# A change to a kernel

A Trainium2 kernel in raw Bass for eight cores. Each change is traced through the code before it is run; then its result is given, and at the end why.

## The inputs

From the reference program:

~~~python
kernel_name = 'mk_macaron_d1_jaxref_r8_66164c'
_drawn_inputs = setup_inputs
def setup_inputs(seed: int=0):
    np.random.seed(seed)
    _w = jnp.asarray
    def _L0_attn_setup():
        import jax, jax.numpy as jnp
        import numpy as np
        B, S, E, H, D = (1, 256, 128, 16, 64)
        LAM_INIT = 0.8
        LN_EPS = 1e-05
        key = jax.random.key(seed)
        ks = jax.random.split(key, 6)
        w = 0.02
        return {'X': jax.random.normal(ks[0], (B, S, E), dtype=jnp.float32), 'Wq': jax.random.normal(ks[1], (H, E, 2 * D), dtype=jnp.float32) * w, 'bq': jnp.zeros((H, 2 * D), dtype=jnp.float32), 'Wk': jax.random.normal(ks[2], (H, E, 2 * D), dtype=jnp.float32) * w, 'bk': jnp.zeros((H, 2 * D), dtype=jnp.float32), 'Wv': jax.random.normal(ks[3], (H, E, D), dtype=jnp.float32) * w, 'bv': jnp.zeros((H, D), dtype=jnp.float32), 'Wo': jax.random.normal(ks[4], (H * D, E), dtype=jnp.float32) * w, 'bo': jnp.zeros((E,), dtype=jnp.float32), 'gamma': jnp.ones((E,), dtype=jnp.float32), 'beta': jnp.zeros((E,), dtype=jnp.float32), 'lam': jnp.float32(0.5)}
    _L0_attn_in = _L0_attn_setup()
    def _L0_ffn_setup():
        import jax, jax.numpy as jnp
        import numpy as np
        NUM_EXPERTS = 8
        HIDDEN = 128
        FFN = 512
        BATCH = 2
        SEQ = 256
        key = jax.random.key(seed)
        k_x, k_g, k_u, k_d = jax.random.split(key, 4)
        scale_in = 1.0 / np.sqrt(HIDDEN)
        scale_mid = 1.0 / np.sqrt(FFN)
        return {'hidden_states': jax.random.normal(k_x, (BATCH, SEQ, HIDDEN), dtype=jnp.float32), 'Wg': jax.random.normal(k_g, (NUM_EXPERTS, HIDDEN, FFN), dtype=jnp.float32) * scale_in, 'Wu': jax.random.normal(k_u, (NUM_EXPERTS, HIDDEN, FFN), dtype=jnp.float32) * scale_in, 'Wd': jax.random.normal(k_d, (NUM_EXPERTS, FFN, HIDDEN), dtype=jnp.float32) * scale_mid}
    _L0_ffn_in = _L0_ffn_setup()
    _d = {'L0_attn_X': _L0_attn_in['X'], 'L0_attn_Wq': _L0_attn_in['Wq'], 'L0_attn_bq': _L0_attn_in['bq'], 'L0_attn_Wk': _L0_attn_in['Wk'], 'L0_attn_bk': _L0_attn_in['bk'], 'L0_attn_Wv': _L0_attn_in['Wv'], 'L0_attn_bv': _L0_attn_in['bv'], 'L0_attn_Wo': _L0_attn_in['Wo'], 'L0_attn_bo': _L0_attn_in['bo'], 'L0_attn_gamma': _L0_attn_in['gamma'], 'L0_attn_beta': _L0_attn_in['beta'], 'L0_attn_lam': _L0_attn_in['lam'], 'L0_ffn_Wg': _L0_ffn_in['Wg'], 'L0_ffn_Wu': _L0_ffn_in['Wu'], 'L0_ffn_Wd': _L0_ffn_in['Wd']}
    _x0 = _d['L0_attn_X']
    _d['L0_attn_X'] = jax.random.normal(jax.random.fold_in(jax.random.key(seed), 1), (8, 512, 128), dtype=_x0.dtype)
    del _x0
    return _d
def setup_inputs(seed=0):
    import zlib
    import numpy as np
    out = dict(_drawn_inputs(seed))
    spreads = {'L0_attn_bq': (0.0, 0.8),
     'L0_attn_bk': (0.0, 2.0),
     'L0_attn_bv': (0.0, 0.672),
     'L0_attn_bo': (0.0, 0.27),
     'L0_attn_gamma': (1.0, 0.577),
     'L0_attn_beta': (0.0, 0.605)}
    factors = {'L0_attn_Wq': 8.0, 'L0_attn_Wk': 8.0, 'L0_attn_Wv': 7.524}
    for name, (base, spread) in spreads.items():
        noise = np.random.default_rng([zlib.crc32(name.encode()), seed]).standard_normal(out[name].shape)
        drawn = base * np.exp(spread * noise) if base else spread * noise
        out[name] = jnp.asarray(drawn.astype(out[name].dtype))
    for name, factor in factors.items():
        out[name] = (out[name] * factor).astype(out[name].dtype)
    return out
~~~

## The kernel

This version passes the check below. Parts that the changes do not touch are left out, as marked.

~~~python
from contextlib import ExitStack
import concourse.bass as bass
from concourse import mybir
F32 = mybir.dt.float32
F32R = mybir.dt.float32r
ALU = mybir.AluOpType
ACT = mybir.ActivationFunctionType
AX_X = mybir.AxisListType.X
P = 128
CORES = 8
LN_EPS = 1e-5
FFN_SCALE = 0.5
ATTN_SCALE = 1.0 - 0.8
DMA = 16
def f32(ap):
    return ap.bitcast(F32)
def three_pass(nc, out, w_hi, w_lo, m_hi, m_lo, start, stop, low_ready=None, same_group=False):
    nc.tensor.matmul(out, w_hi, m_hi, start=start, stop=False, skip_group_check=same_group)
    nc.tensor.matmul(out, w_lo, m_hi, start=False, stop=False, skip_group_check=same_group)
    if low_ready is not None:
        nc.tensor.wait_ge(*low_ready)
    return nc.tensor.matmul(out, w_hi, m_lo, start=False, stop=stop, skip_group_check=same_group)
def wait(engine, semaphore, count):
    if count > 0:
        engine.wait_ge(semaphore, count)
class Memory:
    def __init__(self, nc, ctx):
        self.nc, self.ctx = nc, ctx
    def sb(self, name, shape, dt=F32):
        return self.ctx.enter_context(self.nc.sbuf_tensor(name, shape, dt))
    def ps(self, name, shape):
        return self.ctx.enter_context(self.nc.psum_tensor(name, shape, F32))
    def sem(self, name):
        return self.ctx.enter_context(self.nc.semaphore(name))
def macaron(nc, X, Wq, bq, Wk, bk, Wv, bv, Wo, bo, gamma, beta, lam, Wg, Wu, Wd, out):
    with ExitStack() as ctx:
        program(nc, Memory(nc, ctx), ctx, X, Wq, bq, Wk, bk, Wv, bv, Wo, bo, gamma, beta, lam, Wg, Wu, Wd, out)
def program(nc, m, ctx, X, Wq, bq, Wk, bk, Wv, bv, Wo, bo, gamma, beta, lam, Wg, Wu, Wd, out):
    NE, E, F = Wg.shape
    S = X.shape[1]
    J = S // P
    H, _, D2 = Wq.shape
    D = Wv.shape[2]
    FC = F // P
    NC = NE * FC
    PASSES = 2
    PAIRS = H // 2
    QT = J
    SLOTS = H * QT
    SCORE_SCALE = D ** -0.5
    assert D2 == 2 * D == P and E == P and FC == 4 and SCORE_SCALE == 0.125 and H % 4 == 0
    RING = 2
    NH = 5
    KB, HB = 3, 4
    E1, E2 = 5, 4
    HALF_SLOTS = 4
    HALVES = 2
    HALF = J // HALVES
    HS = HALF * P
    ident = m.sb("ident", [P, P])
    x_a, x_b = m.sb("x_a", [P, J, E]), m.sb("x_b", [P, J, E])
    z, z_hi, z_lo = m.sb("z", [P, J, E]), m.sb("z_hi", [P, S], F32R), m.sb("z_lo", [P, S], F32R)
    bn, mv, rstd = m.sb("bn", [P, J, 6]), m.sb("mv", [P, J, 2]), m.sb("rstd", [P, J])
    var_eps, minus_half = m.sb("var_eps", [P, J]), m.sb("minus_half", [P, J])
    turn_T, y = m.sb("turn_T", [P, S]), m.sb("y", [P, J, E])
    act_warm = m.sb("act_warm", [P, 1])
    raw = [m.sb(f"raw_{n}", [P, RING, F]) for n in "gud"]
    w_hi = [m.sb(f"w{n}_hi", [P, RING, F], F32R) for n in "gud"]
    w_lo = [m.sb(f"w{n}_lo", [P, RING, F], F32R) for n in "gud"]
    wqk_hi, wqk_lo = m.sb("wqk_hi", [P, H, 2 * P], F32R), m.sb("wqk_lo", [P, H, 2 * P], F32R)
    wv_hi, wv_lo = m.sb("wv_hi", [P, H, D], F32R), m.sb("wv_lo", [P, H, D], F32R)
    wo_hi, wo_lo = m.sb("wo_hi", [P, PAIRS, E], F32R), m.sb("wo_lo", [P, PAIRS, E], F32R)
    bq_s, bk_s, bo_s = m.sb("bq_s", [P, H]), m.sb("bk_s", [P, H]), m.sb("bo_s", [P, 1])
    bv_s = m.sb("bv_s", [P, PAIRS])
    BIAS_ROWS = 2 * H + PAIRS + 1
    bias_rows = m.sb("bias_rows", [BIAS_ROWS, P])
    z8_hi, z8_lo = m.sb("z8_hi", [P, S], F32R), m.sb("z8_lo", [P, S], F32R)
    raw_lam, minus_lam, one_minus_lam = m.sb("raw_lam", [P, 1]), m.sb("minus_lam", [P, 1]), m.sb("one_minus_lam", [P, 1])
    gamma_b, beta_b = m.sb("gamma_b", [P, 1, E]), m.sb("beta_b", [P, 1, E])
    q_hi, q_lo = m.sb("q_hi", [P, KB, S], F32R), m.sb("q_lo", [P, KB, S], F32R)
    k_hi, k_lo = m.sb("k_hi", [P, KB, S], F32R), m.sb("k_lo", [P, KB, S], F32R)
    v_sb = m.sb("v_sb", [P, J, H, D])
    neg_max, sums, recips = m.sb("neg_max", [P, E1, 2]), m.sb("sums", [P, E1, 2]), m.sb("recips", [P, E1, 2])
    e1, e2 = m.sb("e1", [P, E1, S]), m.sb("e2", [P, E2, S])
    room = m.sb("room", [P, HB * J * S])
    probs_kq = room[:].rearrange("p (n k q) -> p n k q", n=HB, k=J)
    QK, V, O = H * 2 * P, H * D, PAIRS * E
    raw_qk = room[:, 0:QK].rearrange("p (h c) -> p h c", h=H)
    raw_v = room[:, QK:QK + V].rearrange("p (h d) -> p h d", h=H)
    raw_o = room[:, QK + V:QK + V + O].rearrange("p (g e) -> p g e", e=E)
    o_hi, o_lo = m.sb("o_hi", [P, S], F32R), m.sb("o_lo", [P, S], F32R)
    gate, hid = e1[:, 0:2], e1[:, 2:4]
    held = [t[:, n] for t in (k_hi, k_lo, q_hi, q_lo) for n in range(KB)]
    h_hi, h_lo = held[0:NH], held[NH:2 * NH]
    psA = [m.ps(f"psA{i}", [P, 2, S]) for i in range(2)]
    psT, psO, psY, psM = m.ps("psT", [P, J, P]), m.ps("psO", [P, S]), m.ps("psY", [P, S]), m.ps("psM", [P, S])
    psG, psU = [psA[0][:, n] for n in range(2)], [psA[1][:, n] for n in range(2)]
    psD = psY
    psH = [psM[:, 0:HS], psO[:, 0:HS]]
    tiles = [slice(half * HALF, (half + 1) * HALF) for half in range(HALVES)]
    cols = [slice(half * HS, (half + 1) * HS) for half in range(HALVES)]
    ident_done, out_done = m.sem("ident_done"), m.sem("out_done")
    x_in = [m.sem(f"x_in{half}") for half in range(HALVES)]
    loaded = [m.sem(f"loaded{s}") for s in range(RING)]
    first_in = [m.sem(f"first_in{k}") for k in range(3)]
    w_first_pool = m.sem("w_first_pool")
    w_hi_done, w_first, w_split, w_hi_dve = m.sem("w_hi_done"), m.sem("w_first"), m.sem("w_split"), m.sem("w_hi_dve")
    in_bias, in_rows, rows_turned, z8_done = m.sem("in_bias"), m.sem("in_rows"), m.sem("rows_turned"), m.sem("z8_done")
    a_hi_done, a_lo_done, bias_done = m.sem("a_hi_done"), m.sem("a_lo_done"), m.sem("bias_done")
    stats_done, mean_done, var_done, rstd_done = m.sem("stats_done"), m.sem("mean_done"), m.sem("var_done"), m.sem("rstd_done")
    z_done, zT_done, z_hi_done, z_lo_done = m.sem("z_done"), m.sem("zT_done"), m.sem("z_hi_done"), m.sem("z_lo_done")
    g_done, u_done, d_done = m.sem("g_done"), m.sem("u_done"), m.sem("d_done")
    gate_done, hid_done, h_hi_done, h_lo_done = m.sem("gate_done"), m.sem("hid_done"), m.sem("h_hi_done"), m.sem("h_lo_done")
    dT_copied, dT_back, x_done = m.sem("dT_copied"), m.sem("dT_back"), m.sem("x_done")
    m_filled, m_hi, m_read = m.sem("m_filled"), m.sem("m_hi"), m.sem("m_read")
    v_read_act, v_read_dve = m.sem("v_read_act"), m.sem("v_read_dve")
    scores, max_done, exp_done, recip_done = m.sem("scores"), m.sem("max_done"), m.sem("exp_done"), m.sem("recip_done")
    e1_scaled, e2_dve, e2_pool, probs_dve, probs_pool = (
        m.sem(n) for n in ("e1_scaled", "e2_dve", "e2_pool", "probs_dve", "probs_pool"))
    probs_T, copied_act, copied_dve = m.sem("probs_T"), m.sem("copied_act"), m.sem("copied_dve")
    pv_done, o_hi_done, o_lo_done, wo_done = m.sem("pv_done"), m.sem("o_hi_done"), m.sem("o_lo_done"), m.sem("wo_done")
    y_T_done, y_turned, y_scaled, residual_done, x2_done = (
        m.sem(n) for n in ("y_T_done", "y_turned", "y_scaled", "residual_done", "x2_done"))
    NORMS = [("z", 0, 0), ("z", 0, 1), ("z", 1, 0), ("z", 1, 1), ("y", 0, 0), ("y", 0, 1), ("z", 2, 0), ("z", 2, 1)]
    X_v, out_v = X[0].rearrange("(p j) e -> p j e", j=J), out[0].rearrange("(p j) e -> p j e", j=J)
    A_PIECES = [(kind, 4 * n, 4 * n + 4) for n in range(H // 4) for kind in "qk"]
    A_PIECES += [("v", 0, H // 2), ("v", H // 2, H), ("o", 0, PAIRS // 2), ("o", PAIRS // 2, PAIRS)]
    A_STEP = {FC * (2 + n // 2) + 1 + n % 2: piece for n, piece in enumerate(A_PIECES)}
    a_in = [m.sem(f"a_in{n}") for n in range(len(A_PIECES))]
    ROW_LOADS, BIASES = 4, 3
    TURN_ROWS, TAKE_ROWS = 12, 14
    def piece_of(piece):
        kind, first, end = piece
        at = slice(first, end)
        if kind == "v":
            return raw_v[:, at], wv_hi[:, at], wv_lo[:, at]
        if kind == "o":
            return raw_o[:, at], wo_hi[:, at], wo_lo[:, at]
        cols = slice(0, P) if kind == "q" else slice(P, 2 * P)
        return raw_qk[:, at, cols], wqk_hi[:, at, cols], wqk_lo[:, at, cols]
    DOWN = 4
    IDLE_TURNS = [(16, 2, 7), (22, 3, 7), (45, 2, 7)]
    def chunk(w, g):
        return w[:, g // FC % RING, g % FC * P:(g % FC + 1) * P]
    def split_due(f, c):
        e, r = divmod(c, FC)
        u = NE * f + e + 1
        return (u, (0, 1, None, 2)[r]) if c < NC and r != 2 and e > 0 and u < PASSES * NE else None
    def loads(u):
        return 3 * DMA * (u // RING + u % RING)
    def lo_count(u):
        return 3 * u
    FIRST = [("k", 0), ("k", 1), ("q", 0), ("q", 1)]
    FIRST_BANK = [psT[:].rearrange("p k q -> p (k q)"), psA[1][:, 0], psO[:], psM[:]]
    HV = H // 2
    M_AT = {2 * n + 1: ("v", n) for n in range(2 * J)}
    for h in range(H - 2):
        early = {H - 4: (0, 1), H - 3: (-1, 0)}.get(h, (0, 2))
        M_AT[h * QT + early[0]] = ("k", h + 2)
        M_AT[h * QT + early[1]] = ("q", h + 2)
    M_ORDER = FIRST + [M_AT[i] for i in sorted(M_AT)]
    M_HEADS = [use for use in M_ORDER if use[0] != "v"]
    def v_of(bank):
        return bank.rearrange("p (h d) -> p h d", d=D)
    def filled(use):
        return m_filled, M_ORDER.index(use) + 1
    def read(use):
        if use[0] == "v":
            on = on_vector(use)
            return (v_read_dve if on else v_read_act), sum(on_vector(("v", k)) == on for k in range(use[1] + 1))
        return m_read, M_HEADS.index(use) + 1
    V_ON_DVE = (1, 3, 5, 7)
    def on_vector(use):
        return use[1] in V_ON_DVE
    MIX, MIX_V, TURN, COPY, M_READ = 1, 3, 4, 5, 1
    WEIGH = [(13, 13), (15, 13), (17, 14), (19, 14)]
    O_HIGH, O_LOW, O_PROJECT = (20, 15), (21, 16), (22, 17)
    LAST = PAIRS - 1
    ORDER = [(h, qt) for h in range(2 * LAST) for qt in range(QT)] + [(2 * LAST + n, qt) for half in tiles for n in range(2) for qt in range(QT)[half]]
    TURNED_LAST, COPIED_LAST = SLOTS + 1, SLOTS + 2
    HALF_AT = (COPIED_LAST, COPIED_LAST + 1)
    LAST_O_HIGH, LAST_PROJECT, LAST_Y, LAST_TURN = 1, 2, 3, 3
    SPARE_T = SLOTS - HALF_SLOTS
    ATTN_STEPS = HALF_AT[1] + LAST_TURN + 1
    DVE_STEPS = COPIED_LAST + 1
    LATE_U = NE + 1
    LATE_STEP = {20: 0, 24: 1, 28: 2}
    def slot_due(i, lag):
        return i - lag if 0 <= i - lag < SLOTS else None
    def turned_at(i):
        return [s for s in range(SLOTS) if min(s + TURN, TURNED_LAST) == i]
    def copied_at(i):
        return [s for s in range(SLOTS) if min(s + COPY, COPIED_LAST) == i]
    def pair_due(i, lags):
        for g in range(LAST):
            if i == 2 * QT * g + lags[g == LAST - 1]:
                return g
        return None
    def bank_t(i):
        if i >= SPARE_T:
            n, bank = divmod(i - SPARE_T, 2)
            return psA[n][:, bank].rearrange("p (k q) -> p k q", q=P)
        return psT[:]
    def half_due(i, lag):
        return HALF_AT.index(i - lag) if i - lag in HALF_AT else None
    SCALED_V, SCALED_LESS, MIXED_V = (0, 2), (2,), (3,)
    COPIED_V = (SLOTS - 3, SLOTS - 1)
    def scaled_by_vector(i):
        return i == SLOTS - 1 or i % QT in SCALED_V and i % (2 * QT) not in SCALED_LESS
    def copied_by_vector(i):
        return i in COPIED_V
    def mixed_by_vector(i):
        return i % QT in MIXED_V
    def count(which, i):
        return sum(s % QT in which for s in range(i + 1))
    def pool_mixed(i):
        return i + 1 - count(MIXED_V, i)
    def e2_scaled(i):
        by_vector = sum(scaled_by_vector(s) for s in range(i + 1))
        return (e2_dve, by_vector) if scaled_by_vector(i) else (e2_pool, i + 1 - by_vector)
    def mixed(i):
        return (probs_dve, count(MIXED_V, i)) if mixed_by_vector(i) else (probs_pool, pool_mixed(i))
    block = ctx.enter_context(nc.Block())
    @block.sync
    def _(sp):
        def load_use(u):
            s = u % RING
            if u == RING:
                sp.wait_ge(w_first, 2)
                sp.wait_ge(w_first_pool, 1)
            elif u > RING:
                sp.wait_ge(w_split, lo_count(u - RING))
            sp.dma_start(raw[0][:, s], Wg[u % NE]).then_inc(loaded[s], DMA)
            sp.dma_start(raw[1][:, s], Wu[u % NE]).then_inc(loaded[s], DMA)
            sp.dma_start(raw[2][:, s].rearrange("p (c n) -> p c n", c=FC),
                         Wd[u % NE].rearrange("(c p) n -> p c n", p=P)).then_inc(loaded[s], DMA)
        def load_piece(n):
            kind, first, end = A_PIECES[n]
            at = slice(first, end)
            if kind == "v":
                sp.dma_start(raw_v[:, at], Wv[at].rearrange("h e d -> e h d")).then_inc(a_in[n], DMA)
            elif kind == "o":
                sp.dma_start(raw_o[:, at], Wo.rearrange("(g p) e -> p g e", p=P)[:, at]).then_inc(a_in[n], DMA)
            elif kind == "q":
                sp.dma_start(raw_qk[:, at, 0:P], Wq[at].rearrange("h e c -> e h c")).then_inc(a_in[n], DMA)
            else:
                sp.dma_start(raw_qk[:, at, P:2 * P], Wk[at].rearrange("h e c -> e h c")).then_inc(a_in[n], DMA)
        def load_rows():
            sp.dma_start(bias_rows[0:H], bq).then_inc(in_rows, DMA)
            sp.dma_start(bias_rows[H:2 * H], bk).then_inc(in_rows, DMA)
            sp.dma_start(bias_rows[2 * H:2 * H + PAIRS], bv.rearrange("(g n) d -> g (n d)", n=2)).then_inc(in_rows, DMA)
            sp.dma_start(bias_rows[2 * H + PAIRS:BIAS_ROWS], bo.rearrange("(a e) -> a e", a=1)).then_inc(in_rows, DMA)
        def load_biases():
            with nc.allow_non_contiguous_dma("one value for all partitions, once"):
                sp.dma_start(gamma_b[:, 0], gamma.rearrange("(a e) -> a e", a=1).to_broadcast([P, E])).then_inc(in_bias, DMA)
                sp.dma_start(beta_b[:, 0], beta.rearrange("(a e) -> a e", a=1).to_broadcast([P, E])).then_inc(in_bias, DMA)
                sp.dma_start(raw_lam[:], lam.rearrange("(a b) -> a b", a=1).to_broadcast([P, 1])).then_inc(in_bias, DMA)
        def load_x(half):
            sp.dma_start(x_a[:, tiles[half]], X_v[:, tiles[half]]).then_inc(x_in[half], DMA)
# ... lines 260 to 280 left out
    def _(pool):
        def norm_scale(norm):
            n, at = NORMS.index(norm), tiles[norm[2]]
            pool.wait_ge(var_done, n + 1)
            nc.gpsimd.tensor_tensor(rstd[:, at], var_eps[:, at], minus_half[:, at], ALU.pow).then_inc(rstd_done, 1)
        def split_low(u, k):
            if u == LATE_U:
                pool.wait_ge(w_hi_dve, k + 1)
            else:
                pool.wait_ge(w_hi_done, 3 * (u if u < LATE_U else u - 1) + k + 1)
            nc.gpsimd.tensor_tensor(w_lo[k][:, u % RING], raw[k][:, u % RING], f32(w_hi[k][:, u % RING]),
                                    ALU.subtract).then_inc(w_split, 1)
        def split_attention(n, piece):
            source, hi, lo = piece_of(piece)
            pool.wait_ge(a_hi_done, n + 1)
            nc.gpsimd.tensor_tensor(lo, source, f32(hi), ALU.subtract).then_inc(a_lo_done, 1)
        def feed_forward(f):
            for c in range(NC):
                if (due := split_due(f, c)) is not None:
                    split_low(*due)
                if f == 0 and c - 1 in A_STEP:
                    split_attention(A_PIECES.index(A_STEP[c - 1]), A_STEP[c - 1])
        def mix(i):
            r1, r2 = recips[:, i % E1, 0:1], recips[:, i % E1, 1:2]
            pool.wait_ge(recip_done, i + 1)
            if not mixed_by_vector(i):
                nc.gpsimd.tensor_scalar(e1[:, i % E1], e1[:, i % E1], r1, 1.0, ALU.mult, ALU.mult).then_inc(e1_scaled, 1)
            if not scaled_by_vector(i):
                nc.gpsimd.tensor_scalar(e2[:, i % E2], e2[:, i % E2], r2, minus_lam[:], ALU.mult, ALU.mult).then_inc(e2_pool, 1)
            if not mixed_by_vector(i):
                pool.wait_ge(e1_scaled, pool_mixed(i))
                pool.wait_ge(*e2_scaled(i))
                nc.gpsimd.tensor_tensor(e1[:, i % E1], e1[:, i % E1], e2[:, i % E2], ALU.add).then_inc(probs_pool, 1)
        nc.gpsimd.memset(ident[:], 0.0).then_inc(ident_done, 1)
        nc.gpsimd.memset(minus_half[:], -0.5).then_inc(ident_done, 1)
# ... lines 316 to 321 left out
        pool.wait_ge(w_hi_done, 2)
        nc.gpsimd.tensor_tensor(w_lo[1][:, 0], raw[1][:, 0], f32(w_hi[1][:, 0]), ALU.subtract).then_inc(w_first_pool, 1)
        for k in range(3):
            split_low(1, k)
# ... lines 326 to 328 left out
        pool.wait_ge(z_hi_done, 2 * HALVES)
        nc.gpsimd.tensor_scalar(z8_hi[:], f32(z_hi[:]), SCORE_SCALE, 1.0, ALU.mult, ALU.mult).then_inc(z8_done, 1)
        pool.wait_ge(z_lo_done, 2 * HALVES)
        nc.gpsimd.tensor_scalar(z8_lo[:], f32(z_lo[:]), SCORE_SCALE, 1.0, ALU.mult, ALU.mult).then_inc(z8_done, 1)
        for i in range(SLOTS + MIX):
            if (past := slot_due(i, MIX)) is not None:
# ... lines 335 to 341 left out
    def _(dve):
        def norm_stats(norm, part):
# ... lines 344 to 348 left out
            for j in range(J)[at]:
                last = nc.vector.bn_stats(bn[:, j], part(j))
            last.then_inc(stats_done, 1)
            dve.wait_ge(stats_done, n + 1)
            for j in range(J)[at]:
                last = nc.vector.bn_aggr(mv[:, j], bn[:, j])
            last.then_inc(mean_done, 1)
            dve.wait_ge(mean_done, n + 1)
            nc.vector.tensor_scalar(var_eps[:, at], mv[:, at, 1], LN_EPS, None, ALU.add).then_inc(var_done, 1)
        def norm_z(norm, part):
            dve.wait_ge(rstd_done, NORMS.index(norm) + 1)
            for j in range(J)[tiles[norm[2]]]:
                nc.vector.tensor_scalar(z[:, j], part(j), mv[:, j, 0:1], rstd[:, j:j + 1],
                                        ALU.subtract, ALU.mult).then_inc(z_done, 1)
        def low_z(n, half):
            dve.wait_ge(z_hi_done, HALVES * n + half + 1)
            nc.vector.tensor_tensor(z_lo[:, cols[half]], psH[half], f32(z_hi[:, cols[half]]), ALU.subtract).then_inc(z_lo_done, 1)
        def low_first(k):
            dve.wait_ge(w_hi_done, k + 1)
            nc.vector.tensor_tensor(w_lo[k][:, 0], raw[k][:, 0], f32(w_hi[k][:, 0]), ALU.subtract).then_inc(w_first, 1)
        def small_biases():
            dve.wait_ge(in_bias, BIASES * DMA)
            nc.vector.tensor_scalar(minus_lam[:], raw_lam[:], -1.0, None, ALU.mult).then_inc(bias_done, 1)
            nc.vector.tensor_scalar(gamma_b[:], gamma_b[:], ATTN_SCALE, None, ALU.mult).then_inc(bias_done, 1)
            nc.vector.tensor_scalar(one_minus_lam[:], raw_lam[:], -1.0, 1.0, ALU.mult, ALU.add).then_inc(bias_done, 1)
            dve.wait_ge(rows_turned, 1)
            nc.vector.tensor_scalar(bq_s[:], psT[:, 0, 0:H], SCORE_SCALE, None, ALU.mult).then_inc(bias_done, 1)
            nc.vector.tensor_copy(bk_s[:], psT[:, 0, H:2 * H]).then_inc(bias_done, 1)
            nc.vector.tensor_copy(bo_s[:], psT[:, 0, 2 * H + PAIRS:BIAS_ROWS]).then_inc(bias_done, 1)
            dve.wait_ge(bias_done, 6)
            nc.vector.tensor_scalar(bv_s[:], psT[:, 0, 2 * H:2 * H + PAIRS], one_minus_lam[:], None, ALU.mult).then_inc(bias_done, 1)
        def hidden(g):
            wait(dve, h_lo_done, g - 1)
            dve.wait_ge(gate_done, g + 1)
            dve.wait_ge(u_done, g + 1)
            nc.vector.tensor_tensor(hid[:, g % 2], psU[g % 2], gate[:, g % 2], ALU.mult).then_inc(hid_done, 1)
        def low_h(g):
            dve.wait_ge(h_hi_done, g + 1)
            nc.vector.tensor_tensor(h_lo[g % NH], hid[:, g % 2], f32(h_hi[g % NH]), ALU.subtract).then_inc(h_lo_done, 1)
        def feed_forward(f, x_from, x_to):
            for c in range(NC + 1):
                if c < NC:
                    hidden(NC * f + c)
                if c >= 1:
                    low_h(NC * f + c - 1)
                if f == 0 and c == TAKE_ROWS:
                    small_biases()
            for half in range(HALVES):
                at = tiles[half]
                dve.wait_ge(dT_back, HALVES * f + half + 1)
                nc.vector.scalar_tensor_tensor(x_to[:, at], psH[half].rearrange("p (j e) -> p j e", e=E), FFN_SCALE, x_from[:, at],
                                               ALU.mult, ALU.add).then_inc(x_done, 1)
        def low_m(use, psM_=psM[:]):
            kind, k = use
            dve.wait_ge(m_hi, M_HEADS.index(use) + 1)
            hi, lo, bias = (q_hi, q_lo, bq_s) if kind == "q" else (k_hi, k_lo, bk_s)
            nc.vector.scalar_tensor_tensor(lo[:, k % KB], psM_, bias[:, k:k + 1], f32(hi[:, k % KB]), ALU.add, ALU.subtract).then_inc(m_read, 1)
        def copy_v(use):
            half, st = divmod(use[1], J)
            dve.wait_ge(*filled(use))
            nc.vector.tensor_copy(v_sb[:, st, half * HV:(half + 1) * HV], v_of(psM[:])).then_inc(v_read_dve, 1)
        def maximum(i):
            for n in range(2):
                dve.wait_ge(scores, 2 * i + n + 1)
                nc.vector.tensor_reduce(neg_max[:, i % E1, n:n + 1], psA[i % 2][:, n], axis=AX_X, op=ALU.max, negate=True).then_inc(max_done, 1)
        def reciprocals(i):
            dve.wait_ge(exp_done, 2 * i + 2)
            nc.vector.reciprocal(recips[:, i % E1], sums[:, i % E1]).then_inc(recip_done, 1)
            if scaled_by_vector(i):
                dve.wait_ge(recip_done, i + 1)
                nc.vector.tensor_scalar(e2[:, i % E2], e2[:, i % E2], recips[:, i % E1, 1:2], minus_lam[:],
                                        ALU.mult, ALU.mult).then_inc(e2_dve, 1)
        def mix(i):
            dve.wait_ge(*e2_scaled(i))
            nc.vector.scalar_tensor_tensor(e1[:, i % E1], e1[:, i % E1], recips[:, i % E1, 0:1], e2[:, i % E2],
                                           ALU.mult, ALU.add).then_inc(probs_dve, 1)
        def copy_p(i):
            h, qt = ORDER[i]
            wait(dve, pv_done, (h - HB) // 2 + 1)
            dve.wait_ge(probs_T, i + 1)
            nc.vector.tensor_copy(probs_kq[:, h % HB, :, qt * P:(qt + 1) * P], bank_t(i)).then_inc(copied_dve, 1)
        def low_o(g):
            dve.wait_ge(o_hi_done, g + 1)
            nc.vector.scalar_tensor_tensor(o_lo[:], psO[:], bv_s[:, g:g + 1], f32(o_hi[:]), ALU.add, ALU.subtract).then_inc(o_lo_done, 1)
        def low_last_o(half):
            dve.wait_ge(o_hi_done, LAST + half + 1)
            nc.vector.scalar_tensor_tensor(o_lo[:, cols[half]], psH[half], bv_s[:, LAST:LAST + 1], f32(o_hi[:, cols[half]]), ALU.add, ALU.subtract).then_inc(o_lo_done, 1)
        def turned_y(j):
            half, n = divmod(j, HALF)
            return psH[half][:, n * P:(n + 1) * P]
        def output_stats(half):
            dve.wait_ge(y_turned, half + 1)
            norm_stats(("y", 0, half), turned_y)
        def scale_output(half):
            for j in range(J)[tiles[half]]:
                last = nc.vector.scalar_tensor_tensor(y[:, j], turned_y(j), mv[:, j, 0:1], gamma_b[:, 0], ALU.subtract, ALU.mult)
            last.then_inc(y_scaled, 1)
        def output(half):
            dve.wait_ge(rstd_done, NORMS.index(("y", 0, half)) + 1)
            dve.wait_ge(y_scaled, half + 1)
            for j in range(J)[tiles[half]]:
                last = nc.vector.scalar_tensor_tensor(x_a[:, j], y[:, j], rstd[:, j:j + 1], x_a[:, j], ALU.mult, ALU.add)
            last.then_inc(x2_done, 1)
        def attention():
            for half in range(HALVES):
                low_z(1, half)
            for use, bank in zip(FIRST[:-1], FIRST_BANK):
                low_m(use, bank)
            for i in range(DVE_STEPS):
                if i < SLOTS:
                    maximum(i)
                if i == 0:
                    low_m(FIRST[-1], FIRST_BANK[-1])
                if (past := slot_due(i, MIX)) is not None:
                    reciprocals(past)
                past = SLOTS - 1 if i == SLOTS else slot_due(i, MIX_V)
                if past is not None and mixed_by_vector(past) and (past < SLOTS - 1 or i == SLOTS):
                    mix(past)
                if (g := pair_due(i, O_LOW)) is not None:
                    low_o(g)
                if i - M_READ in M_AT:
                    use = M_AT[i - M_READ]
                    if use[0] != "v":
                        low_m(use)
                    elif on_vector(use):
                        copy_v(use)
                for past in copied_at(i):
                    if copied_by_vector(past):
                        copy_p(past)
                if i in LATE_STEP:
                    k = LATE_STEP[i]
                    dve.wait_ge(loaded[LATE_U % RING], loads(LATE_U))
                    nc.vector.tensor_copy(w_hi[k][:, LATE_U % RING], raw[k][:, LATE_U % RING]).then_inc(w_hi_dve, 1)
            nc.vector.scalar_tensor_tensor(x_a[:], beta_b[:].to_broadcast([P, J, E]), ATTN_SCALE, x_b[:],
                                           ALU.mult, ALU.add).then_inc(residual_done, 1)
            low_last_o(0)
            low_last_o(1)
            dve.wait_ge(residual_done, 1)
            output_stats(0)
            scale_output(0)
            output_stats(1)
            output(0)
            dve.wait_ge(x2_done, 1)
            norm_stats(("z", 2, 0), lambda j: x_a[:, j])
            scale_output(1)
            output(1)
            dve.wait_ge(x2_done, 2)
            norm_stats(("z", 2, 1), lambda j: x_a[:, j])
            for half in range(HALVES):
                norm_z(("z", 2, half), lambda j: x_a[:, j])
            for half in range(HALVES):
                low_z(2, half)
        def first_norms(n, x):
            for half in range(HALVES):
                norm_stats(("z", n, half), lambda j: x[:, j])
            for half in range(HALVES):
                norm_z(("z", n, half), lambda j: x[:, j])
# ... lines 506 to 518 left out
    def _(act):
        def split_high(u, k):
            if u == 0:
                act.wait_ge(first_in[k], DMA)
            else:
                act.wait_ge(loaded[u % RING], loads(u))
            wait(act, (g_done, u_done, d_done)[k], FC * (u - RING + 1))
            nc.scalar.activation(w_hi[k][:, u % RING], raw[k][:, u % RING], ACT.Copy).then_inc(w_hi_done, 1)
        def high_attention(n):
            source, hi, _lo = piece_of(A_PIECES[n])
            act.wait_ge(a_in[n], DMA)
            nc.scalar.activation(hi, source, ACT.Copy).then_inc(a_hi_done, 1)
        def high_z(n, half):
            act.wait_ge(zT_done, HALVES * n + half + 1)
            nc.scalar.activation(z_hi[:, cols[half]], psH[half], ACT.Copy).then_inc(z_hi_done, 1)
        def gates(g):
            wait(act, hid_done, g - 1)
            act.wait_ge(g_done, g + 1)
            nc.scalar.activation(gate[:, g % 2], psG[g % 2], ACT.Silu).then_inc(gate_done, 1)
        def high_h(g):
            wait(act, d_done, g - NH + 1)
            act.wait_ge(hid_done, g + 1)
            nc.scalar.activation(h_hi[g % NH], hid[:, g % 2], ACT.Copy).then_inc(h_hi_done, 1)
        def feed_forward(f):
            for c in range(NC + 1):
                if c < NC:
                    gates(NC * f + c)
                if c >= 1:
                    high_h(NC * f + c - 1)
                if (due := split_due(f, c)) is not None:
                    split_high(*due)
                if f == 0 and c in A_STEP:
                    high_attention(A_PIECES.index(A_STEP[c]))
            act.wait_ge(d_done, NC * (f + 1))
            for half in range(HALVES):
                nc.scalar.activation(turn_T[:, cols[half]], psD[:, cols[half]], ACT.Copy).then_inc(dT_copied, 1)
        def high_m(use, psM_=psM[:]):
            kind, k = use
            act.wait_ge(*filled(use))
            wait(act, scores, 2 * QT * (k - KB + 1))
            hi, bias = (q_hi, bq_s) if kind == "q" else (k_hi, bk_s)
            nc.scalar.activation(hi[:, k % KB], psM_, ACT.Identity, bias=bias[:, k:k + 1]).then_inc(m_hi, 1)
        def copy_v(use):
            half, st = divmod(use[1], J)
            act.wait_ge(*filled(use))
            nc.scalar.activation(v_sb[:, st, half * HV:(half + 1) * HV], v_of(psM[:]), ACT.Copy).then_inc(v_read_act, 1)
        def exps(i):
            wait(act, probs_T, i - E1 + 1)
            if i >= E2:
                act.wait_ge(*mixed(i - E2))
            for n, e in enumerate((e1[:, i % E1], e2[:, i % E2])):
                act.wait_ge(max_done, 2 * i + n + 1)
                nc.scalar.activation(e, psA[i % 2][:, n], ACT.Exp, bias=neg_max[:, i % E1, n:n + 1],
                                     accum_out=sums[:, i % E1, n:n + 1]).then_inc(exp_done, 1)
        def copy_p(i):
            h, qt = ORDER[i]
            wait(act, pv_done, (h - HB) // 2 + 1)
            act.wait_ge(probs_T, i + 1)
            nc.scalar.activation(probs_kq[:, h % HB, :, qt * P:(qt + 1) * P], bank_t(i), ACT.Copy).then_inc(copied_act, 1)
        def high_o(g):
            wait(act, wo_done, g)
            act.wait_ge(pv_done, g + 1)
            nc.scalar.activation(o_hi[:], psO[:], ACT.Identity, bias=bv_s[:, g:g + 1]).then_inc(o_hi_done, 1)
        def attention():
            act.wait_ge(bias_done, 7)
            for use, bank in zip(FIRST, FIRST_BANK):
                high_m(use, bank)
            for i in range(ATTN_STEPS):
                if i == COPY:
                    act.wait_ge(a_lo_done, len(A_PIECES))
                for past in copied_at(i):
                    if not copied_by_vector(past):
                        copy_p(past)
                if i - M_READ in M_AT:
                    use = M_AT[i - M_READ]
                    if use[0] != "v":
                        high_m(use)
                    elif not on_vector(use):
                        copy_v(use)
                if i < SLOTS:
                    exps(i)
                if (g := pair_due(i, O_HIGH)) is not None:
                    high_o(g)
                if (half := half_due(i, LAST_O_HIGH)) is not None:
                    act.wait_ge(wo_done, LAST)
                    act.wait_ge(pv_done, LAST + half + 1)
                    nc.scalar.activation(o_hi[:, cols[half]], psH[half], ACT.Identity, bias=bv_s[:, LAST:LAST + 1]).then_inc(o_hi_done, 1)
                if (half := half_due(i, LAST_Y)) is not None:
                    act.wait_ge(wo_done, LAST + half + 1)
                    nc.scalar.activation(turn_T[:, cols[half]], psY[:, cols[half]], ACT.Identity, bias=bo_s[:]).then_inc(y_T_done, 1)
            nc.scalar.activation(act_warm[:], ident[:, 0:1], ACT.Silu)
        act.wait_ge(ident_done, 3)
# ... lines 611 to 626 left out
    def _(pe):
        def keep_clock(turns):
            for _ in range(turns):
                nc.tensor.matmul(psT[:, 0], ident[:], ident[:], start=True, stop=True, is_transpose=True)
        def transpose_z(n):
            if n == 1:
                pe.wait_ge(bias_done, 7)
            for half in range(HALVES):
                keep_clock(IDLE_TURNS[n][half])
                for j in range(HALF):
                    pe.wait_ge(z_done, J * n + half * HALF + j + 1)
                    last = nc.tensor.matmul(psH[half][:, j * P:(j + 1) * P], z[:, half * HALF + j], ident[:], start=True, stop=True,
                                            is_transpose=True)
                last.then_inc(zT_done, 1)
        def gate_up(g, low_ready):
            wait(pe, gate_done, g - 1)
            three_pass(nc, psG[g % 2], chunk(w_hi[0], g), chunk(w_lo[0], g), z_hi[:], z_lo[:], True, True, low_ready).then_inc(g_done, 1)
            if g == 0:
                pe.wait_ge(w_first_pool, 1)
            wait(pe, hid_done, g - 1)
            three_pass(nc, psU[g % 2], chunk(w_hi[1], g), chunk(w_lo[1], g), z_hi[:], z_lo[:], True, True).then_inc(u_done, 1)
        def down(g):
            if g == 0:
                pe.wait_ge(w_first, 2)
            elif g % FC == 0:
                pe.wait_ge(w_split, lo_count(g // FC))
            pe.wait_ge(h_lo_done, g + 1)
            three_pass(nc, psD[:], chunk(w_hi[2], g), chunk(w_lo[2], g), h_hi[g % NH], h_lo[g % NH],
                       g % NC == 0, g % NC == NC - 1).then_inc(d_done, 1)
        def feed_forward(f, n):
            keep_clock(IDLE_TURNS[n][HALVES])
            pe.wait_ge(z_hi_done, HALVES * (n + 1))
            for c in range(NC + DOWN):
# ... lines 660 to 668 left out
                if f == 0 and c == TURN_ROWS:
                    pe.wait_ge(in_rows, ROW_LOADS * DMA)
                    nc.tensor.matmul(psT[:, 0, 0:BIAS_ROWS], bias_rows[:], ident[0:BIAS_ROWS, 0:BIAS_ROWS], start=True, stop=True,
                                     is_transpose=True).then_inc(rows_turned, 1)
            for half in range(HALVES):
                pe.wait_ge(dT_copied, HALVES * f + half + 1)
                turn_back(half).then_inc(dT_back, 1)
        def turn_back(half):
            for j in range(HALF):
                last = nc.tensor.matmul(psH[half][:, j * P:(j + 1) * P], turn_T[:, half * HS + j * P:half * HS + (j + 1) * P], ident[:],
                                        start=True, stop=True, is_transpose=True)
            return last
        def fill_m(use, psM_=psM[:], low_ready=None):
            kind, k = use
            if kind == "v":
                half, st = divmod(k, J)
                at, heads = slice(st * P, (st + 1) * P), slice(half * HV, (half + 1) * HV)
                last = three_pass(nc, psM_, z_hi[:, at], z_lo[:, at], wv_hi[:, heads].rearrange("p h d -> p (h d)"),
                                  wv_lo[:, heads].rearrange("p h d -> p (h d)"), True, True)
            else:
                at = slice(0, P) if kind == "q" else slice(P, 2 * P)
                hi, lo = (z8_hi, z8_lo) if kind == "q" else (z_hi, z_lo)
                last = three_pass(nc, psM_, wqk_hi[:, k, at], wqk_lo[:, k, at], hi[:], lo[:], True, True, low_ready)
            last.then_inc(m_filled, 1)
        def score(i):
            h, qt = ORDER[i]
            at, n = slice(qt * P, (qt + 1) * P), h % KB
            if qt == 0:
                pe.wait_ge(*read(("k", h)))
                pe.wait_ge(*read(("q", h)))
            wait(pe, exp_done, 2 * (i - 1))
            for step, (q, k) in enumerate(((q_hi, k_hi), (q_lo, k_hi), (q_hi, k_lo))):
                for softmax, rows in enumerate((slice(0, D), slice(D, P))):
                    last = nc.tensor.matmul(psA[i % 2][:, softmax], q[rows, n, at], k[rows, n], start=step == 0, stop=step == 2)
                    if step == 2:
                        last.then_inc(scores, 1)
        def wait_copied(slots):
            by_vector = sum(copied_by_vector(s) for s in range(slots))
            wait(pe, copied_dve, by_vector)
            wait(pe, copied_act, slots - by_vector)
        def transpose_p(i):
            if i >= SPARE_T:
                pe.wait_ge(exp_done, 2 * (SLOTS - 1 + (i - SPARE_T) // 2))
            else:
                wait_copied(i)
            pe.wait_ge(*mixed(i))
            for kt in range(J):
                last = nc.tensor.matmul(bank_t(i)[:, kt], e1[:, i % E1, kt * P:(kt + 1) * P], ident[:], start=True, stop=True, is_transpose=True)
            last.then_inc(probs_T, 1)
        def weigh_v(g, kt):
            if kt == 0:
                wait(pe, o_lo_done, g)
                wait_copied(2 * QT * (g + 1))
            for head in range(2):
                h = 2 * g + head
                last = nc.tensor.matmul(psO[head * D:(head + 1) * D], v_sb[:, kt, h], probs_kq[:, h % HB, kt],
                                        start=(kt == 0), stop=(kt == J - 1))
            if kt == J - 1:
                last.then_inc(pv_done, 1)
        def weigh_last(half):
            if half == 0:
                pe.wait_ge(*read(M_ORDER[-1]))
            else:
                pe.wait_ge(o_lo_done, LAST)
            wait_copied(SLOTS - 2 * QT + 2 * HALF * (half + 1))
            for kt in range(J):
                for head in range(2):
                    h = 2 * LAST + head
                    last = nc.tensor.matmul(psH[half][head * D:(head + 1) * D], v_sb[:, kt, h], probs_kq[:, h % HB, kt, cols[half]],
                                            start=(kt == 0), stop=(kt == J - 1))
            last.then_inc(pv_done, 1)
        def project_last(half):
            if half == 1:
                pe.wait_ge(y_T_done, 1)
            pe.wait_ge(o_lo_done, LAST + half + 1)
            three_pass(nc, psY[:, cols[half]], wo_hi[:, LAST], wo_lo[:, LAST], o_hi[:, cols[half]], o_lo[:, cols[half]],
                       False, True, same_group=half == 1).then_inc(wo_done, 1)
        def project_o(g):
            pe.wait_ge(o_lo_done, g + 1)
            three_pass(nc, psY[:], wo_hi[:, g], wo_lo[:, g], o_hi[:], o_lo[:], g == 0, g == PAIRS - 1).then_inc(wo_done, 1)
        def attention():
            pe.wait_ge(a_lo_done, len(A_PIECES))
            keep_clock(IDLE_TURNS[1][HALVES])
            pe.wait_ge(z_hi_done, 2 * HALVES)
            for n, use in enumerate(FIRST):
                if use == ("q", 0):
                    pe.wait_ge(z8_done, 1)
                fill_m(use, FIRST_BANK[n], {("k", 0): (z_lo_done, 2 * HALVES), ("q", 0): (z8_done, 2)}.get(use))
            score(0)
            for i in range(ATTN_STEPS):
                if i + 1 < SLOTS:
                    score(i + 1)
                for past in turned_at(i):
                    transpose_p(past)
                if i in M_AT:
                    pe.wait_ge(*read(M_ORDER[M_ORDER.index(M_AT[i]) - 1]))
                    fill_m(M_AT[i])
                for kt, lag in enumerate(WEIGH):
                    if (g := pair_due(i, lag)) is not None:
                        weigh_v(g, kt)
                if (g := pair_due(i, O_PROJECT)) is not None:
                    project_o(g)
                if i in HALF_AT:
                    weigh_last(HALF_AT.index(i))
                if (half := half_due(i, LAST_TURN)) is not None:
                    pe.wait_ge(y_T_done, half + 1)
                    turn_back(half).then_inc(y_turned, 1)
                if (half := half_due(i, LAST_PROJECT)) is not None:
                    project_last(half)
# ... lines 778 to 784 left out
_INS = ["L0_attn_X", "L0_attn_Wq", "L0_attn_bq", "L0_attn_Wk", "L0_attn_bk", "L0_attn_Wv", "L0_attn_bv", "L0_attn_Wo",
        "L0_attn_bo", "L0_attn_gamma", "L0_attn_beta", "L0_attn_lam", "L0_ffn_Wg", "L0_ffn_Wu", "L0_ffn_Wd"]
def kernel(**inputs):
# ... lines 788 to 793 left out
    for name in _INS:
# ... lines 795 to 799 left out
        args.append(nc.dram_tensor(f"in_{name}_dram", shape, _mybir.dt.from_np(a.dtype), kind="ExternalInput").ap())
    x = arrays.pop("in_L0_attn_X_dram")
    out = nc.dram_tensor("out_0_dram", (1,) + x.shape[1:], _mybir.dt.float32, kind="ExternalOutput").ap()
# ... lines 803 to 806 left out
~~~

## The check

Each version is built for the chip and then run in the instruction-level simulator with its race detector on. The run must end, and the outputs must be finite and agree with the reference within bounds. A version can fail by a data race, a semaphore race, a deadlock, NaN or inf, wrong values, a read of memory that it has not written, or a refusal by the build. The simulator fills memory that was never written with NaN and refuses most reads of bytes that still belong to an earlier tile. The race detector takes semaphore waits and drains, with what follows from them, as order. Queue order serves between TensorE's matmuls and transposes, except in the row-tile case below; on another engine it does not order a compute instruction's write after an earlier compute instruction's read, whatever the distance. It also counts as data races, when nothing orders them, two engines on one PSUM bank and 32-partition quadrant, reads included; two matmuls from different row tiles of one tiling mode into one bank and quadrant; and two Pool instructions in which different Q7 cores both read or both write the same 16 partitions, the cores being counted from each operand's start partition. A wait on an engine's compute instruction covers its earlier compute instructions. Most reads of SBUF or PSUM bytes last written under another tensor's name are refused, padding included.

## Change 1, to the kernel above

~~~diff
--- before.py
+++ after.py
@@ -77,8 +77,8 @@
     z8_hi, z8_lo = m.sb("z8_hi", [P, S], F32R), m.sb("z8_lo", [P, S], F32R)
     raw_lam, minus_lam, one_minus_lam = m.sb("raw_lam", [P, 1]), m.sb("minus_lam", [P, 1]), m.sb("one_minus_lam", [P, 1])
     gamma_b, beta_b = m.sb("gamma_b", [P, 1, E]), m.sb("beta_b", [P, 1, E])
-    q_hi, q_lo = m.sb("q_hi", [P, KB, S], F32R), m.sb("q_lo", [P, KB, S], F32R)
-    k_hi, k_lo = m.sb("k_hi", [P, KB, S], F32R), m.sb("k_lo", [P, KB, S], F32R)
+    h_room = m.sb("h_room", [P, 2 * KB, S], F32R)
+    q_s, k_s = m.sb("q_s", [P, KB, S]), m.sb("k_s", [P, KB, S])
     v_sb = m.sb("v_sb", [P, J, H, D])
     neg_max, sums, recips = m.sb("neg_max", [P, E1, 2]), m.sb("sums", [P, E1, 2]), m.sb("recips", [P, E1, 2])
     e1, e2 = m.sb("e1", [P, E1, S]), m.sb("e2", [P, E2, S])
@@ -90,7 +90,7 @@
     raw_o = room[:, QK + V:QK + V + O].rearrange("p (g e) -> p g e", e=E)
     o_hi, o_lo = m.sb("o_hi", [P, S], F32R), m.sb("o_lo", [P, S], F32R)
     gate, hid = e1[:, 0:2], e1[:, 2:4]
-    held = [t[:, n] for t in (k_hi, k_lo, q_hi, q_lo) for n in range(KB)]
+    held = [h_room[:, n] for n in range(2 * KB)] + [o_hi[:], o_lo[:], z8_hi[:], z8_lo[:]]
     h_hi, h_lo = held[0:NH], held[NH:2 * NH]
     psA = [m.ps(f"psA{i}", [P, 2, S]) for i in range(2)]
     psT, psO, psY, psM = m.ps("psT", [P, J, P]), m.ps("psO", [P, S]), m.ps("psY", [P, S]), m.ps("psM", [P, S])
@@ -112,7 +112,7 @@
     g_done, u_done, d_done = m.sem("g_done"), m.sem("u_done"), m.sem("d_done")
     gate_done, hid_done, h_hi_done, h_lo_done = m.sem("gate_done"), m.sem("hid_done"), m.sem("h_hi_done"), m.sem("h_lo_done")
     dT_copied, dT_back, x_done = m.sem("dT_copied"), m.sem("dT_back"), m.sem("x_done")
-    m_filled, m_hi, m_read = m.sem("m_filled"), m.sem("m_hi"), m.sem("m_read")
+    m_filled, k_read, q_read = m.sem("m_filled"), m.sem("k_read"), m.sem("q_read")
     v_read_act, v_read_dve = m.sem("v_read_act"), m.sem("v_read_dve")
     scores, max_done, exp_done, recip_done = m.sem("scores"), m.sem("max_done"), m.sem("exp_done"), m.sem("recip_done")
     e1_scaled, e2_dve, e2_pool, probs_dve, probs_pool = (
@@ -168,7 +168,7 @@
         if use[0] == "v":
             on = on_vector(use)
             return (v_read_dve if on else v_read_act), sum(on_vector(("v", k)) == on for k in range(use[1] + 1))
-        return m_read, M_HEADS.index(use) + 1
+        return (k_read if use[0] == "k" else q_read), sum(kind == use[0] for kind, _ in M_HEADS[0:M_HEADS.index(use) + 1])
     V_ON_DVE = (1, 3, 5, 7)
     def on_vector(use):
         return use[1] in V_ON_DVE
@@ -398,11 +398,11 @@
                 dve.wait_ge(dT_back, HALVES * f + half + 1)
                 nc.vector.scalar_tensor_tensor(x_to[:, at], psH[half].rearrange("p (j e) -> p j e", e=E), FFN_SCALE, x_from[:, at],
                                                ALU.mult, ALU.add).then_inc(x_done, 1)
-        def low_m(use, psM_=psM[:]):
-            kind, k = use
-            dve.wait_ge(m_hi, M_HEADS.index(use) + 1)
-            hi, lo, bias = (q_hi, q_lo, bq_s) if kind == "q" else (k_hi, k_lo, bk_s)
-            nc.vector.scalar_tensor_tensor(lo[:, k % KB], psM_, bias[:, k:k + 1], f32(hi[:, k % KB]), ALU.add, ALU.subtract).then_inc(m_read, 1)
+        def take_q(use, psM_=psM[:]):
+            _, k = use
+            dve.wait_ge(*filled(use))
+            wait(dve, scores, 2 * QT * (k - KB + 1))
+            nc.vector.tensor_scalar(q_s[:, k % KB], psM_, bq_s[:, k:k + 1], None, ALU.add).then_inc(q_read, 1)
         def copy_v(use):
             half, st = divmod(use[1], J)
             dve.wait_ge(*filled(use))
@@ -452,13 +452,12 @@
         def attention():
             for half in range(HALVES):
                 low_z(1, half)
-            for use, bank in zip(FIRST[:-1], FIRST_BANK):
-                low_m(use, bank)
+            take_q(FIRST[2], FIRST_BANK[2])
             for i in range(DVE_STEPS):
                 if i < SLOTS:
                     maximum(i)
                 if i == 0:
-                    low_m(FIRST[-1], FIRST_BANK[-1])
+                    take_q(FIRST[3], FIRST_BANK[3])
                 if (past := slot_due(i, MIX)) is not None:
                     reciprocals(past)
                 past = SLOTS - 1 if i == SLOTS else slot_due(i, MIX_V)
@@ -468,9 +467,9 @@
                     low_o(g)
                 if i - M_READ in M_AT:
                     use = M_AT[i - M_READ]
-                    if use[0] != "v":
-                        low_m(use)
-                    elif on_vector(use):
+                    if use[0] == "q":
+                        take_q(use)
+                    elif use[0] == "v" and on_vector(use):
                         copy_v(use)
                 for past in copied_at(i):
                     if copied_by_vector(past):
@@ -552,12 +551,11 @@
             act.wait_ge(d_done, NC * (f + 1))
             for half in range(HALVES):
                 nc.scalar.activation(turn_T[:, cols[half]], psD[:, cols[half]], ACT.Copy).then_inc(dT_copied, 1)
-        def high_m(use, psM_=psM[:]):
-            kind, k = use
+        def take_k(use, psM_=psM[:]):
+            _, k = use
             act.wait_ge(*filled(use))
             wait(act, scores, 2 * QT * (k - KB + 1))
-            hi, bias = (q_hi, bq_s) if kind == "q" else (k_hi, bk_s)
-            nc.scalar.activation(hi[:, k % KB], psM_, ACT.Identity, bias=bias[:, k:k + 1]).then_inc(m_hi, 1)
+            nc.scalar.activation(k_s[:, k % KB], psM_, ACT.Identity, bias=bk_s[:, k:k + 1]).then_inc(k_read, 1)
         def copy_v(use):
             half, st = divmod(use[1], J)
             act.wait_ge(*filled(use))
@@ -581,8 +579,8 @@
             nc.scalar.activation(o_hi[:], psO[:], ACT.Identity, bias=bv_s[:, g:g + 1]).then_inc(o_hi_done, 1)
         def attention():
             act.wait_ge(bias_done, 7)
-            for use, bank in zip(FIRST, FIRST_BANK):
-                high_m(use, bank)
+            take_k(FIRST[0], FIRST_BANK[0])
+            take_k(FIRST[1], FIRST_BANK[1])
             for i in range(ATTN_STEPS):
                 if i == COPY:
                     act.wait_ge(a_lo_done, len(A_PIECES))
@@ -591,9 +589,9 @@
                         copy_p(past)
                 if i - M_READ in M_AT:
                     use = M_AT[i - M_READ]
-                    if use[0] != "v":
-                        high_m(use)
-                    elif not on_vector(use):
+                    if use[0] == "k":
+                        take_k(use)
+                    elif use[0] == "v" and not on_vector(use):
                         copy_v(use)
                 if i < SLOTS:
                     exps(i)
@@ -697,11 +695,8 @@
                 pe.wait_ge(*read(("k", h)))
                 pe.wait_ge(*read(("q", h)))
             wait(pe, exp_done, 2 * (i - 1))
-            for step, (q, k) in enumerate(((q_hi, k_hi), (q_lo, k_hi), (q_hi, k_lo))):
-                for softmax, rows in enumerate((slice(0, D), slice(D, P))):
-                    last = nc.tensor.matmul(psA[i % 2][:, softmax], q[rows, n, at], k[rows, n], start=step == 0, stop=step == 2)
-                    if step == 2:
-                        last.then_inc(scores, 1)
+            for softmax, rows in enumerate((slice(0, D), slice(D, P))):
+                nc.tensor.matmul(psA[i % 2][:, softmax], q_s[rows, n, at], k_s[rows, n], start=True, stop=True).then_inc(scores, 1)
         def wait_copied(slots):
             by_vector = sum(copied_by_vector(s) for s in range(slots))
             wait(pe, copied_dve, by_vector)
~~~

### Trace

1. The diff, in order:
   - Allocation: `q_hi, q_lo, k_hi, k_lo` go; `h_room` [P, 2*KB, S] F32R and `q_s`, `k_s` [P, KB, S] F32 come.
   - `held`: now `h_room` slots plus `o_hi, o_lo, z8_hi, z8_lo`.
   - Semaphores: `m_hi`, `m_read` go; `k_read`, `q_read` come.
   - `read`: counts per kind instead of by `M_HEADS` position.
   - VectorE: `low_m` becomes `take_q`; the prologue takes q0, and q1 is taken at i == 0; the loop takes only q and v.
   - ScalarE: `high_m` becomes `take_k`; the prologue takes k0 and k1; the loop takes only k and v.
   - TensorE: `score` becomes two single fp32 matmuls into the two banks of `psA[i % 2]`.

2. Space. With S = 512, J = 4 and KB = 3, the removed tensors take 4 * 3 * 2048 = 24576 bytes per partition. Added: `h_room` 6 * 2048 = 12288, plus `q_s` and `k_s` 2 * 6144 = 12288. The growth is zero.

3. Does `held` have enough entries? `2 * KB` = 6 slots plus 4 tensors gives 10, and `held[NH:2 * NH]` needs 5..9. So `h_hi` is h_room 0..4, and `h_lo` is h_room 5, `o_hi`, `o_lo`, `z8_hi`, `z8_lo`. All are [P, S] F32R. The count is exact.

4. Do the borrowed tensors clash between phases? The Pool writes of `z8_hi` wait for `z_hi_done` 4, which follows normalisation of the first feed-forward's output. That output passes through `act.wait_ge(d_done, NC * (f + 1))`, so the `down` matmuls reading `h_lo` have finished. The ScalarE write of `o_hi` in attention follows that same wait.
   In the second feed-forward, `low_h` on VectorE overwrites `o_hi`, `o_lo` and the z8 pair. The last TensorE reads of o are in `project_last(1)`; its `wo_done` goes to ScalarE, then `y_T_done`, `turn_back`, `y_turned`, which VectorE awaits in `output_stats(1)`. VectorE's own `low_last_o` reads are covered by the same chain, through `o_lo_done`. The z8 pair is last read by the final q fill, which `take_q` awaits by `filled(use)`. The reuse is ordered.

5. Operands. `take_q` is a `tensor_scalar` with one PSUM tensor input, an SBUF per-partition scalar `bq_s` and an SBUF output; that is legal on VectorE. `bq_s` was written on VectorE before `dve.wait_ge(bias_done, 6)`, which covers its increment. `take_k` uses an Identity activation with `bk_s` after `bias_done` 7. The score matmuls take fp32 operands on both sides, 64 rows each, with output 512 fp32, one 2 KiB bank. The two row tiles, rows 0..63 and 64..127, go to different banks of `psA[i % 2]`, so the row-tile rule of the Trainium skill's PSUM page is kept. Each matmul carries its own `scores` increment, so the total remains 2 per slot.

6. Ring reuse of `q_s` and `k_s`. For k = 3, both takes wait for `scores` 2 * 4 * 1 = 8, all four slots of head 0. For k = 15 the wait is 8 * 13 = 104, the end of head 12, which held the same slot. `scores` increments sit on the matmuls that do the reading. Reuse is closed.

7. The counts of `read`. `("k", 0)` gives `k_read` 1, `("k", 1)` gives 2, `("q", 0)` gives `q_read` 1, `("q", 1)` gives 2. For head h both are h + 1, since each kind is filled in head order. Each semaphore has one incrementing engine, in its order: k on ScalarE, q on VectorE. No mixed increments arise.

8. `psM` refills. Before each `fill_m(M_AT[i])`, TensorE waits for `read` of the previous use. The first such previous use is q1, in `psM`, giving `q_read` 2. Later a k use waits on ScalarE's count and a q use on VectorE's, and v uses keep their own semaphores. The `psM` bank is always drained first.

9. The prologue banks. `FIRST_BANK` puts k0 in `psT`, k1 in `psA[1][:, 0]`, q0 in `psO` and q1 in `psM`. Which waits protect each from the next TensorE write?
   - `psT`: the first `transpose_p(0)` waits for `mixed(0)`, behind exps(0) on ScalarE, which follows both takes of k. Closed.
   - `psO`: `weigh_v(0, 0)` is at i = 13, behind `wait_copied(8)` and earlier behind `score(0)`'s `q_read` 1. Closed.
   - `psA[1][:, 0]`: next written by `score(1)`, since i % 2 = 1 and softmax = 0. This needs a close trace.

10. Trace of `score(1)`. The old `read(("q", 0))` was `m_read` 3, and `m_read` counted k0, k1, q0, so it covered the read of k1. Now `score(0)` waits for `k_read` 1 and `q_read` 1. The former is `take_k` of k0 only; the latter is q0 on VectorE.
    In the loop's i = 0, `score(i + 1)` is `score(1)`: `ORDER[1]` is (0, 1), so `qt == 0` is false and neither read wait is issued. Next, `wait(pe, exp_done, 2 * (i - 1))` has count 0, and `wait` emits nothing when `count > 0` fails. The matmul with `start=True` then writes `psA[1][:, 0]`.

11. Is ScalarE's `take_k(FIRST[1], FIRST_BANK[1])`, which reads that bank, ordered before it by another path? It is queued after `take_k` of k0, so `k_read` 1 says nothing about it; `k_read` 2 is needed. `q_read` 1 comes from VectorE, whose `take_q` waits only for `m_filled` 3, a TensorE increment. The `z8_done` waits on TensorE come from Pool, which waits on `z_hi_done` and `z_lo_done`, all before the k takes. Between `score(0)` and `score(1)` the loop issues nothing else on TensorE. `k_read` 2 is first awaited by `score(4)`, at head 1. No path remains, so a ScalarE read and a TensorE write share one bank and all its quadrants without an order.

12. Consequence in values. If `score(1)` ran early, part of k1 could be replaced by scores, making head 1's keys wrong; the Trainium skill's PSUM page also makes any two engines on one bank and quadrant at once a collision. Either way the detector meets the missing order first, near the start of attention.

13. Weighing. Space, `held`, ring reuse, refills and operand rules close. The lost cover of k1's read in `psA[1][:, 0]`, caused by splitting `m_read` into two counts, is structural: no printed wait supplies it on any schedule. No stall appears, because every awaited count is reached. The forecast is a data race between ScalarE's read of k1 and `score(1)`.

Verdict before the run: it fails with a data race (chance of passing: 4 in 100).

### Result

The version failed with a data race.

~~~text
PsumBankConflict: PSUM bank conflict (core 0): PE WRITE(psA1) and the earlier Activation READ(psA1) both use PSUM bank 2, partitions 0-31, and nothing orders them: the earlier instruction is Activation instruction #113 and engine PE is only synchronized with Activation instructions through #112.
Prior Instruction I-1948 : ACT Activation wait:S[m_filled]>=2 out=[dt.float32@k_s_set+512:[[1536, 128], [1, 512]]] in=[dt.float32@psA1_set:[[1024, 128], [1, 512]], dt.float32@bk_s_set+1:[[16, 128], [1, 1]], 1, 0] func=ActivationFunctionType.Identity  update:S[k_read]++1
Current Instruction I-3333 :  PE Matmult out=[dt.float32@psA1_set:[[1024, 128], [1, 512]]] in=[dt.float32@k_s_set:[[1536, 64], [1, 512]], dt.float32@q_s_set+128:[[1536, 64], [1, 128]]] start_tensor_calc=True stop_tensor_calc=True tile_size=(64, 128) tile_position=(0, 0)  update:S[scores]++1
~~~

## Trying a fix

Steps 10 and 11 found this. Activation #113, at `m_filled` 2, writes `k_s` slot 1 from `psA1`; #112 is the k0 take. PE's `q_s` offset 128 is `score(1)`. PE needs `k_read` 2 before that write; waiting after `score(0)` leaves the first score unaffected.

~~~diff
--- before.py
+++ after.py
@@ -751,4 +751,5 @@
                 fill_m(use, FIRST_BANK[n], {("k", 0): (z_lo_done, 2 * HALVES), ("q", 0): (z8_done, 2)}.get(use))
             score(0)
+            pe.wait_ge(*read(FIRST[1]))
             for i in range(ATTN_STEPS):
                 if i + 1 < SLOTS:
~~~

`read(FIRST[1])` is `k_read` 2, attached to the reported activation, so every write of `psA[1]` follows it. ScalarE reaches that count with only `m_filled` 2, already issued, hence no deadlock. The other prologue banks are covered by `k_read` 1, `q_read` 1 and `q_read` 2. The remaining risk is a fault hidden later, in the borrowed `held` tensors, in left-out lines or in fp32 score values; the printed waits appear to close those. Chance of passing: 90 in 100.

The patched version passed the check.

The run confirms that the one wait orders k1's read before `score(1)` and leaves no reported fault; the patched version was not run on a chip. The patch cures the fault, giving up only overlap of `score(1)` with that take. In the forecast, "every write of `psA[1]`" is false: the k1 fill and the first feed-forward write it earlier. "only `m_filled` 2" omits `bias_done` 7, which TensorE had already awaited.

## Why change 1 failed

Before the change, `read(("q", 0))` was `m_read` 3, which covered k1's read for `score(1)`. The rule is that two engines on one PSUM bank and quadrant need an order; the check states it, and the Trainium skill's PSUM page measures the collision. On a chip the missing order could raise that error and return wrong data, or overwrite k1 before it is read; how often was not run.

The trace in hindsight. The forecast was right, and by the real cause. Steps 9 to 11 decided it. One detail of step 11 can mislead: `score(4)` is the first to wait for the count `k_read` 2 itself, but that is not the first wait to cover k1's take. At i = 1, `score(2)` waits for `exp_done` 2, which follows both takes on ScalarE, and the fill of v0 then waits for `k_read` 3. Both come after `score(1)`, so the finding stands. Steps 4 and 6, on reuse of the z8, o, `q_s` and `k_s` tensors, and step 8, on `psM` refills, are consistent with the patched version passing in the simulator with only this wait added. Step 4 touched on feed-forward lines partly left out, but the verdict did not rest on them. The trace named no second fault, and none showed.

To carry over. When one semaphore counting several reads is split by kind or engine, list every wait on the old count and the earlier reads it covered implicitly, especially of a borrowed PSUM bank that a different function later overwrites.
